# A change to a kernel

A Trainium2 kernel in raw Bass. Each change is traced through the code before it is run; then its result is given, and at the end why.

## The inputs

From the reference program:

~~~python
kernel_name = 'mk_gnn_ffn_d1_gnn_r8_5a1e03'
~~~

The reference program's inputs, by name, type and shape:

~~~text
x: float32 [6250, 256]
src: int32 [206250]
dst: int32 [206250]
L0_gnn_W: float32 [256, 8, 32]
L0_gnn_att_src: float32 [8, 32]
L0_gnn_att_dst: float32 [8, 32]
L0_gnn_bias: float32 [256]
L0_ffn_gate_w: float32 [256, 16]
L0_ffn_gate_b: float32 [16]
L0_ffn_w1: float32 [16, 256, 512]
L0_ffn_b1: float32 [16, 512]
L0_ffn_w2: float32 [16, 512, 256]
L0_ffn_b2: float32 [16, 256]
L0_ffn_gamma: float32 [256]
L0_ffn_beta: float32 [256]
~~~

## The kernel

This version passes the check below. Parts that the changes do not touch are left out, as marked.

~~~python
from contextlib import ExitStack
import concourse.bass as bass
from concourse import mybir
ALU = mybir.AluOpType
ACT = mybir.ActivationFunctionType
AX = mybir.AxisListType
F32 = mybir.dt.float32
BF16 = mybir.dt.bfloat16
I32 = mybir.dt.int32
U32 = mybir.dt.uint32
P = 128
N = 6250
E = 206250
D = 256
H = 8
HD = D // H
NB = (N + P - 1) // P
# ... lines 18 to 22 left out
WCOL = D + 2 * H
# ... lines 24 to 28 left out
GS = 4
W = 64
GW = W // GS
EDGE_PAD = SEG + W
NEG = -1.0e30
MASK = -2.0e30
X = 16
F = 512
FC = F // P
DC = D // P
# ... lines 39 to 43 left out
class Steps:
    def __init__(self, eng, sem, base=0):
        self.eng, self.sem, self.base, self.n = eng, sem, base, 0
    def do(self, ins):
        ins.then_inc(self.sem, 1)
        self.n += 1
    def settle(self):
        after(self.eng, self.sem, self.base + self.n)
def after(eng, sem, value):
    if not isinstance(value, int) or value > 0:
        eng.wait_ge(sem, value)
def peeled(eng, n, body):
    body(0)
    with eng.Fori(1, n) as k:
        body(k)
def alternating(eng, n, body):
    body(0, 0, 0)
    body(1, 1, 0)
    with eng.Fori(1, n // 2) as k:
# ... lines 63 to 66 left out
def cycling(eng, n, ring, body):
    for i in range(ring):
        body(i, i, 0)
    with eng.Fori(1, n // ring) as k:
# ... lines 71 to 74 left out
def gnn_ffn_kernel(nc, x, src, dst, w, att_src, att_dst, bias, gate_w, gate_b, w1, b1, w2, b2, gamma, beta, out):
    src_pad = nc.dram_tensor("src_pad", [E + EDGE_PAD, 1], I32).ap()
    dst_pad = nc.dram_tensor("dst_pad", [E + EDGE_PAD, 1], I32).ap()
    table = nc.dram_tensor("table", [NPAD, TROW], F32).ap()
    records = nc.dram_tensor("records", [NPAD, RROW], F32).ap()
    xy = nc.dram_tensor("xy", [NPAD, 2 * D], F32).ap()
    queue_in = nc.dram_tensor("queue_in", [ROWS, D], F32).ap()
    queue_out = nc.dram_tensor("queue_out", [ROWS, D], F32).ap()
    with ExitStack() as ctx:
        def sb(name, shape, dt=F32):
            return ctx.enter_context(nc.sbuf_tensor(name, shape, dt))
        def sem(name):
            return ctx.enter_context(nc.semaphore(name))
        bank = [ctx.enter_context(nc.psum_tensor(f"bank{i}", [P, 512], F32)) for i in range(8)]
        ident = sb("ident", [P, P])
        upper = sb("upper", [P, P], BF16)
        ones_b = sb("ones_b", [P, P], BF16)
# ... lines 92 to 98 stand in the diff
        share = sb("share", [P, NB, TOP])
        rank = sb("rank", [P, NB, TOP])
        chosen = sb("chosen", [P, X], BF16)
        ids = sb("ids", [P, NB], I32)
        build_graph(nc, ctx, locals())
        attend(nc, ctx, locals())
        experts(nc, ctx, locals())
def build_graph(nc, outer, g):
    x, src, dst, w, att_src, att_dst = (g[k] for k in ("x", "src", "dst", "w", "att_src", "att_dst"))
    src_pad, dst_pad, table, records, queue_in = (g[k] for k in ("src_pad", "dst_pad", "table", "records", "queue_in"))
    ident, upper, ones_b, iota_x, iota_w, eps, plan, arena, rec, bank = (
        g[k] for k in ("ident", "upper", "ones_b", "iota_x", "iota_w", "eps", "plan", "arena", "rec", "bank"))
    EDGE_ROWS = 250
    at = [NB * RROW]
    with ExitStack() as ctx:
        def sb(name, shape, dt=F32):
            return ctx.enter_context(nc.sbuf_tensor(name, shape, dt))
        def sem(name):
            return ctx.enter_context(nc.semaphore(name))
        def spare(words):
            a = arena[:, at[0]:at[0] + words]
            at[0] += words
            assert at[0] <= 2 * W * TROW
# ... lines 122 to 140 left out
        tail_i = sb("tail_i", [1, NSEG], I32)
# ... lines 142 to 144 left out
        seg_at = sb("seg_at", [P, NB], I32)
        seg_row = spare(SRING * SEG).bitcast(I32).rearrange("p (r s) -> p r s", r=SRING)
        junk = spare(2 * SEG).rearrange("p (b s) -> p b s", b=2)
        in_seg = sb("in_seg", [P, NB])
        start = sb("start", [P, NB + 1])
        deg = sb("deg", [P, NB])
        key = sb("key", [P, NB])
        classes = spare(KEYS * NB // 2).bitcast(BF16).rearrange("p (k t) -> p k t", k=KEYS)
        carry = spare(KEYS * NB // 2).bitcast(BF16).rearrange("p (k t) -> p k t", k=KEYS)
        running = spare(KEYS * NB // 2).bitcast(BF16).rearrange("p (k t) -> p k t", k=KEYS)
        count = sb("count", [P, 1])
        count_b = sb("count_b", [P, P])
        upto = sb("upto", [P, 1])
        passed = sb("passed", [P, NB], BF16)
        position = sb("position", [P, NB])
        position_i = sb("position_i", [P, NB], I32)
        deg_max = sb("deg_max", [P, 1])
# ... lines 162 to 167 stand in the diff
        zrow = sb("zrow", [P, EDGE_PAD], I32)
        zeros = spare(2 * D)
        x_loaded = sem("x_loaded")
        w_loaded = sem("w_loaded")
        tail_loaded = sem("tail_loaded")
        edges_padded = sem("edges_padded")
        pads_ready = sem("pads_ready")
        pool_made = sem("pool_made")
        vec = sem("vec")
        vec_b = sem("vec_b")
        scratch_stored = sem("scratch_stored")
        tail_row_ready = sem("tail_row_ready")
        tail_spread = sem("tail_spread")
        seg_found = sem("seg_found")
        seg_gathered = [sem(f"seg_gathered{i}") for i in range(SRING)]
# ... lines 183 to 258 left out
        def _(pool):
            own = Steps(pool, pool_made)
            own.do(nc.gpsimd.memset(ident[:], 0.0))
# ... lines 262 to 265 left out
            own.do(nc.gpsimd.affine_select(out=ident[:], in_=ident[:], compare_op=ALU.not_equal, fill=1.0, base=0,
# ... lines 267 to 276 left out
            own.do(nc.gpsimd.iota(iota_w[:], [[1, W]], base=0, channel_multiplier=0, allow_small_or_imprecise_dtypes=True))
# ... lines 278 to 302 left out
        def _(dve):
# ... lines 304 to 309 left out
            own.do(nc.vector.memset(start[:, NB:NB + 1], float(E)))
# ... lines 311 to 325 left out
            nc.vector.tensor_scalar(seg_at[:], full_seg[:], float(SEG), None, ALU.mult).then_inc(seg_found, 1)
            dve.wait_ge(w_loaded, 16 * (DC + 2))
            for c in range(DC):
                for i in range(2):
                    dve.wait_ge(w_ready, 2 * c)
                    own.do(nc.vector.tensor_tensor(watt[:, i, :], w_sb[:, c, 0:D], att[:, i, :], ALU.mult))
# ... lines 332 to 337 left out
            def normalise(k):
# ... lines 339 to 343 left out
                steps.do(nc.vector.tensor_tensor(gap[:], stats[:, :, 1], stats[:, :, 4], ALU.subtract))
                steps.do(nc.vector.tensor_tensor(spread[:], stats[:, :, 2], stats[:, :, 5], ALU.add))
                steps.settle()
                steps.do(nc.vector.tensor_tensor(gap[:], gap[:], gap[:], ALU.mult))
                steps.do(nc.vector.tensor_scalar(mean[:], mean[:], 0.5, None, ALU.mult))
                steps.settle()
                nc.vector.scalar_tensor_tensor(out=spread[:], in0=gap[:], scalar=D / 4.0, in1=spread[:],
                                               op0=ALU.mult, op1=ALU.add).then_inc(var_ready, 1)
# ... lines 352 to 354 left out
                for j in range(B1):
                    after(dve, xn_turned, (k - 1) * B1 + j + 1)
                    nc.vector.tensor_scalar(xn[:, j, :], rec[:, bass.ds(k * B1 + j, 1), 0:D].rearrange("p o d -> p (o d)"),
                                            mean[:, j:j + 1], rstd[:, j:j + 1], ALU.subtract, ALU.mult
# ... lines 359 to 369 left out
            nc.vector.scalar_tensor_tensor(out=start[:, 0:NB], in0=full_seg[:], scalar=float(SEG), in1=in_seg[:],
                                           op0=ALU.mult, op1=ALU.add).then_inc(start_ready, 1)
            dve.wait_ge(start_ready, 1)
            dve.wait_ge(end_spread, 1)
            own.do(nc.vector.tensor_tensor(deg[:], ps_small[:, 0:NB], start[:, 0:NB], ALU.subtract))
            own.settle()
            own.do(nc.vector.tensor_scalar(key[:], deg[:], float(KEYS - 1), -1.0, ALU.min, ALU.mult))
            nc.vector.tensor_reduce(deg_max[:], deg[:], AX.X, ALU.max).then_inc(max_ready, 1)
            own.settle()
            own.do(nc.vector.tensor_scalar(key[:], key[:], float(KEYS - 1), None, ALU.add))
            own.do(nc.vector.tensor_copy(rec[:, :, C_START:C_START + 1].bitcast(I32), start[:, 0:NB].unsqueeze(2)))
# ... lines 381 to 386 left out
            nc.vector.tensor_tensor_scan(running.rearrange("p k t -> p (k t)"), carry.rearrange("p k t -> p (k t)"),
                                         classes.rearrange("p k t -> p (k t)"), 0.0, ALU.mult, ALU.add
# ... lines 389 to 397 left out
            for t in range(NB):
                dve.wait_ge(ranked, t + 1)
                if t >= 2:
                    dve.wait_ge(rank_read, t - 1)
                nc.vector.tensor_tensor_reduce(junk[:, t % 2, 0:KEYS], ps_rank[t % 2][:, 0:KEYS], classes[:, :, t], 1.0, 0.0,
                                               ALU.mult, ALU.add, position[:, t:t + 1]).then_inc(rank_read, 1)
                if t % B1 == B1 - 1:
                    dve.wait_ge(rank_read, t + 1)
                    nc.vector.tensor_copy(position_i[:, t - B1 + 1:t + 1], position[:, t - B1 + 1:t + 1]).then_inc(position_ready, 1)
            dve.wait_ge(max_turned, 1)
            own.do(nc.vector.tensor_reduce(deg_top[:], ps_tail[0:1, 0:P], AX.X, ALU.max))
            dve.wait_ge(blocks_counted, 1)
            own.do(nc.vector.tensor_scalar(k_max[:], ps_small[0:1, 128:128 + NB], -1.0, float(KEYS - 1), ALU.mult, ALU.add))
            own.settle()
            own.do(nc.vector.tensor_scalar(k_hit[:], k_max[:], float(KEYS - 1), deg_top[:, 0:1], ALU.is_ge, ALU.mult))
# ... lines 413 to 436 stand in the diff
            act.wait_ge(pool_made, POOL_MADE)
            def move_out(k):
                act.wait_ge(var_ready, k + 1)
                nc.scalar.activation(std[:], spread[:], ACT.Sqrt, bias=eps[:, 0:1], scale=1.0 / D).then_inc(std_ready, 1)
                for j in range(B1):
                    t = k * B1 + j
                    act.wait_ge(xn_turned, t + 1)
                    nc.scalar.copy(xnT[:, j % 2, :, :].rearrange("p c n -> p (c n)"), ps_turn[j % 2][:, 0:D]).then_inc(xnT_ready, 1)
                    act.wait_ge(projected, t + 1)
                    after(act, h_stored[j], k * 16)
                    nc.scalar.copy(rec[:, bass.ds(t, 1), C_ADST:C_ADST + H].rearrange("p o h -> p (o h)"),
                                   ps_proj[j % 2][:, TROW:WCOL]).then_inc(adst_ready, 1)
                    nc.scalar.copy(hrow[:, j, :], ps_proj[j % 2][:, 0:TROW]).then_inc(hrow_ready, 1)
            peeled(nc.scalar, NB // B1, move_out)
        @block.tensor
        def _(pe):
# ... lines 453 to 456 left out
            def project(k):
                def turn(j):
                    pe.wait_ge(xn_ready, k * B1 + j + 1)
                    after(pe, xnT_ready, k * B1 + (j - 1 if j else -1))
                    for c in range(DC):
                        last = nc.tensor.transpose(ps_turn[j % 2][:, c * P:(c + 1) * P], xn[:, j, c * P:(c + 1) * P], ident[:])
                    last.then_inc(xn_turned, 1)
                turn(0)
                for j in range(B1):
# ... lines 466 to 469 left out
                    for c in range(DC):
                        last = nc.tensor.matmul(ps_proj[j % 2][:, 0:WCOL], xnT[:, j % 2, c, :], w_sb[:, c, :],
                                                start=(c == 0), stop=(c == DC - 1))
                    last.then_inc(projected, 1)
# ... lines 474 to 478 left out
            for t in range(NB):
                last = nc.tensor.matmul(ps_small[:, 64:65], classes[:, :, t], ones_b[:, 0:1], start=(t == 0), stop=(t == NB - 1))
            last.then_inc(counted, 1)
# ... lines 482 to 495 left out
            nc.tensor.transpose(ps_tail[0:1, 0:P], deg_max[:], ident[:]).then_inc(max_turned, 1)
def attend(nc, outer, g):
    src_pad, table, records, xy = (g[k] for k in ("src_pad", "table", "records", "xy"))
    bias, gate_w, gate_b = (g[k] for k in ("bias", "gate_w", "gate_b"))
    ident, upper, ones_b, iota_x, iota_w, eps, plan, arena, bank = (
        g[k] for k in ("ident", "upper", "ones_b", "iota_x", "iota_w", "eps", "plan", "arena", "bank"))
    pick, share, rank, chosen, ids = (g[k] for k in ("pick", "share", "rank", "chosen", "ids"))
    MOST_GROUPS = (E + GS - 1) // GS
    MOST_WINDOWS = (MOST_GROUPS + GW - 1) // GW
    MOST_BEFORE = E // GS + 2 * NB
    MOST_SLOTS = E + 2 * NB
# ... lines 507 to 510 left out
    with ExitStack() as ctx:
        def sb(name, shape, dt=F32):
            return ctx.enter_context(nc.sbuf_tensor(name, shape, dt))
        def sem(name):
            return ctx.enter_context(nc.semaphore(name))
        rows = [arena[:, i * W * TROW:(i + 1) * W * TROW].rearrange("p (s r) -> p s r", r=TROW) for i in range(2)]
        recb = sb("recb", [P, 2, RROW])
        starts = sb("starts", [P, NB], I32)
        win_at = sb("win_at", [P, 2], I32)
        win_was = sb("win_was", [P, 2], I32)
        win_next = sb("win_next", [P, 2], I32)
        shift = sb("shift", [P, 2], I32)
        nbr = sb("nbr", [P, 2, W], I32)
        logit = sb("logit", [P, W, H])
        prob = sb("prob", [P, W, H])
        mask = sb("mask", [P, W])
# ... lines 527 to 545 left out
        score = sb("score", [P, X])
        best = sb("best", [P, 8])
        best_i = sb("best_i", [P, 8], U32)
        best_f = sb("best_f", [P, TOP])
        gap = sb("gap2", [P, 1])
        ratio = sb("ratio", [P, 1])
        pick_now = sb("pick_now", [P, TOP, X])
        rank_now = sb("rank_now", [P, TOP])
        both = sb("both", [P, X], BF16)
        junk = sb("junk2", [P, TOP, X])
        consts = sem("consts")
        shift_made = sem("shift_made")
        own_pool = [sem(f"own_pool{p}") for p in range(2)]
        starts_loaded = sem("starts_loaded")
        rec_loaded = [sem(f"rec_loaded{p}") for p in range(2)]
# ... lines 561 to 566 stand in the diff
        probs_ready = [sem(f"probs_ready{p}") for p in range(2)]
        win_steps = [sem(f"win_steps{p}") for p in range(2)]
        blk_steps = sem("blk_steps")
        gate_steps = sem("gate_steps")
        mean_ready = sem("mean_ready")
        squared = sem("squared")
        std_ready = sem("std_ready2")
        y_ready = sem("y_ready")
        y_turned = sem("y_turned")
        yT_ready = sem("yT_ready")
        scored = sem("scored")
        gap_ready = sem("gap_ready")
        ratio_ready = sem("ratio_ready")
        both_ready = sem("both_ready")
        queued = sem("queued")
        xy_stored = [sem(f"xy_stored{p}") for p in range(2)]
        ps_sum = [bank[0], bank[1]]
        ps_y = bank[2]
        ps_gate = bank[3]
# ... lines 586 to 599 stand in the diff
        block = ctx.enter_context(nc.Block())
        @block.sync
        def _(sp):
            with nc.allow_non_contiguous_dma(reason="one word of each record"):
                sp.dma_start(starts[:].unsqueeze(2), records[:, C_START:C_START + 1].bitcast(I32).rearrange("(b p) o -> p b o", p=P)
                             ).then_inc(starts_loaded, 16)
            sp.dma_start(bias_b[:], bias.rearrange("(o d) -> o d", o=1).partition_broadcast(P)).then_inc(consts, 16)
            sp.dma_start(gate_bb[:], gate_b.rearrange("(o d) -> o d", o=1).partition_broadcast(P)).then_inc(consts, 16)
            sp.dma_start(gate_sb[:], gate_w.rearrange("(c p) x -> p c x", p=P)).then_inc(consts, 16)
            def load(b, p, k):
                after(sp, y_ready, b - 1)
                sp.dma_start(recb[:, p, :], records[bass.ds(b * P, P), :]).then_inc(rec_loaded[p], 16)
                if not (isinstance(b, int) and b < 2):
                    sp.dma_start(xy[bass.ds(b * P - 2 * P, P), :], xy_out[:, p, :]).then_inc(xy_stored[p], 16)
            alternating(sp, NB, load)
# ... lines 615 to 620 left out
        def _(pool):
            def fetch_nbrs(p, steps, b):
                at = win_next[:, p:p + 1] if b is None else starts[:, bass.ds(b, 1)]
                steps.settle()
                steps.do(nc.gpsimd.tensor_tensor(win_at[:, p:p + 1], at, shift[:, 0:1], ALU.add))
                steps.settle()
                steps.do(nc.gpsimd.tensor_tensor(win_was[:, p:p + 1], win_at[:, p:p + 1], shift[:, 0:1], ALU.add))
                nc.gpsimd.indirect_dma_start(nbr[:, p, :], None, src_pad[:, :],
                                             bass.IndirectOffsetOnAxis(ap=win_at[:, p:p + 1], axis=0),
                                             bounds_check=E, oob_is_err=False).then_inc(nbr_loaded[p], 16)
            pool.wait_ge(blk_steps, 2)
            nc.gpsimd.memset(shift[:, 0:1], 0).then_inc(shift_made, 1)
            nc.gpsimd.memset(shift[:, 1:2], W).then_inc(shift_made, 1)
            nc.gpsimd.memset(nbr[:, :, :], 0).then_inc(shift_made, 1)
            pool.wait_ge(shift_made, 3)
# ... lines 636 to 650 stand in the diff
                    def slot(s):
                        nc.gpsimd.indirect_dma_start(rows[p][:, s, :], None, table[:, :],
                                                     bass.IndirectOffsetOnAxis(ap=nbr[:, p, s:s + 1], axis=0)
                                                     ).then_inc(rows_gathered[p], 16)
                    slot(0)
                    for s in range(1, W):
                        if s == GS and not (isinstance(b, int) and b == NB - 1):
                            with nc.gpsimd.If(w < 1):
                                q = 1 - p
# ... lines 660 to 667 stand in the diff
                            slot(s)
            alternating(nc.gpsimd, NB, gather)
        @block.vector
        def _(dve):
            for p in range(2):
                nc.vector.memset(rows[p][:, :, D:TROW], 0.0).then_inc(blk_steps, 1)
            nc.vector.memset(chosen[:], 0.0).then_inc(blk_steps, 1)
            dve.wait_ge(blk_steps, 3)
            for p in range(2):
                nc.vector.sem_inc(sum_taken[p], 1)
            dve.wait_ge(consts, 48)
            def gate_pick(b):
                steps = Steps(dve, gate_steps, b * GATE_STEPS)
                dve.wait_ge(scored, b + 1)
                steps.do(nc.vector.tensor_tensor(score[:], ps_gate[:, 0:X], gate_bb[:], ALU.add))
# ... lines 683 to 686 left out
                nc.vector.tensor_tensor(gap[:], best[:, 1:2], best[:, 0:1], ALU.subtract).then_inc(gap_ready, 1)
# ... lines 688 to 697 left out
                steps.do(nc.vector.tensor_scalar(gap[:], ratio[:], 1.0, None, ALU.add))
                steps.settle()
                steps.do(nc.vector.reciprocal(share[:, bass.ds(b, 1), 0:1].rearrange("p o x -> p (o x)"), gap[:]))
                steps.settle()
                steps.do(nc.vector.tensor_tensor(share[:, bass.ds(b, 1), 1:2].rearrange("p o x -> p (o x)"), ratio[:],
                                                 share[:, bass.ds(b, 1), 0:1].rearrange("p o x -> p (o x)"), ALU.mult))
                return steps
            def gate_rank(b, steps):
                dve.wait_ge(queued, b + 1)
                for c in range(TOP):
                    steps.do(nc.vector.tensor_tensor_reduce(
                        junk[:, c, :], ps_rank[:, 0:X], pick_now[:, c, :], 1.0, 0.0, ALU.mult, ALU.add, rank_now[:, c:c + 1]))
                steps.do(nc.vector.tensor_tensor(chosen[:], chosen[:], both[:], ALU.add))
                steps.settle()
                steps.do(nc.vector.tensor_copy(rank[:, bass.ds(b, 1), :].rearrange("p o x -> p (o x)"), rank_now[:]))
# ... lines 713 to 721 stand in the diff
                blk.do(nc.vector.memset(top[:], NEG))
                blk.do(nc.vector.memset(denom[:], 0.0))
                blk.do(nc.vector.memset(acc[:], 0.0))
                blk.do(nc.vector.tensor_copy(left[:], recb[:, p, C_DEG:C_DEG + 1]))
# ... lines 726 to 732 stand in the diff
                    win.do(nc.vector.tensor_tensor(logit[:], rows[p][:, :, D:TROW],
                                                   recb[:, p, C_ADST:C_ADST + H].unsqueeze(1).to_broadcast([P, W, H]), ALU.add))
                    win.do(nc.vector.tensor_scalar(mask[:], iota_w[:], left[:, 0:1], MASK, ALU.is_ge, ALU.mult))
                    win.settle()
                    win.do(nc.vector.scalar_tensor_tensor(out=logit[:], in0=logit[:], scalar=SLOPE, in1=logit[:],
                                                          op0=ALU.mult, op1=ALU.max))
                    win.settle()
                    win.do(nc.vector.tensor_tensor(logit[:], logit[:], mask[:].unsqueeze(2).to_broadcast([P, W, H]), ALU.add))
                    win.settle()
                    win.do(nc.vector.tensor_reduce(top_new[:], logit[:].rearrange("p s h -> p h s"), AX.X, ALU.max))
                    win.settle()
                    win.do(nc.vector.tensor_tensor(top_new[:], top_new[:], top[:], ALU.max))
                    win.settle()
                    nc.vector.tensor_tensor(drop[:], top[:], top_new[:], ALU.subtract).then_inc(logits_ready[p], 1)
                    nc.vector.tensor_tensor(logit[:], logit[:], top_new[:].unsqueeze(1).to_broadcast([P, W, H]),
                                            ALU.subtract).then_inc(logits_ready[p], 1)
                    win.do(nc.vector.tensor_scalar(left[:], left[:], float(-W), None, ALU.add))
                    dve.wait_ge(logits_ready[p], (seen + 1) * 2)
                    win.do(nc.vector.tensor_copy(top[:], top_new[:]))
                    dve.wait_ge(probs_ready[p], (seen + 1) * 2)
                    win.do(nc.vector.tensor_reduce(dsum[:], prob[:].rearrange("p s h -> p h s"), AX.X, ALU.add))
                    win.do(nc.vector.tensor_tensor(denom[:], denom[:], fade[:], ALU.mult))
                    win.do(nc.vector.tensor_tensor(acc[:].rearrange("p (h d) -> p h d", h=H), acc[:].rearrange("p (h d) -> p h d", h=H),
                                                   fade[:].unsqueeze(2).to_broadcast([P, H, HD]), ALU.mult))
                    win.settle()
                    win.do(nc.vector.tensor_tensor(denom[:], denom[:], dsum[:], ALU.add))
                    with nc.vector.Fori(0, n) as i:
                        i = i.with_bounds(min_val=0, max_val=GW - 1)
                        slots = rows[p][:, bass.ds(i * GS, GS), 0:D].rearrange("p s (h d) -> p s h d", h=H)
                        nc.vector.tensor_tensor(slots, slots, prob[:, bass.ds(i * GS, GS), :].unsqueeze(3).to_broadcast([P, GS, H, HD]),
                                                ALU.mult).then_inc(weighted[p], 1)
# ... lines 764 to 771 stand in the diff
                    win.settle()
                    assert win.n == WINDOW_STEPS, win.n
                    nc.vector.sem_inc(sum_taken[p], 1)
                blk.do(nc.vector.tensor_scalar(denom[:], denom[:], 1e-16, None, ALU.add))
                blk.settle()
                blk.do(nc.vector.reciprocal(denom[:], denom[:]))
                blk.settle()
                a3 = acc[:].rearrange("p (h d) -> p h d", h=H)
                blk.do(nc.vector.tensor_tensor(a3, a3, denom[:].unsqueeze(2).to_broadcast([P, H, HD]), ALU.mult))
                blk.settle()
                blk.do(nc.vector.tensor_tensor(acc[:], acc[:], bias_b[:], ALU.add))
                blk.settle()
                after(dve, xy_stored[p], 16 * k)
                blk.do(nc.vector.scalar_tensor_tensor(out=xy_out[:, p, 0:D], in0=acc[:], scalar=0.0, in1=recb[:, p, 0:D],
                                                      op0=ALU.max, op1=ALU.add, accum_out=total[:]))
                blk.settle()
                nc.vector.tensor_scalar(neg_mean[:], total[:], -1.0 / D, None, ALU.mult).then_inc(mean_ready, 1)
# ... lines 789 to 794 left out
                nc.vector.tensor_scalar(xy_out[:, p, D:2 * D], xy_out[:, p, 0:D], neg_mean[:, 0:1], rstd[:, 0:1],
                                        ALU.add, ALU.mult).then_inc(y_ready, 1)
                dve.wait_ge(y_ready, b + 1)
                assert blk.n == BLOCK_STEPS, blk.n
            alternating(nc.vector, NB, attend_block)
            gate_rank(NB - 1, gate_pick(NB - 1))
        @block.scalar
        def _(act):
            def gate(b):
                act.wait_ge(y_turned, b + 1)
                nc.scalar.copy(yT[:].rearrange("p c n -> p (c n)"), ps_y[:, 0:D]).then_inc(yT_ready, 1)
            def gate_exp(b):
                act.wait_ge(gap_ready, b + 1)
                nc.scalar.activation(ratio[:], gap[:], ACT.Exp).then_inc(ratio_ready, 1)
# ... lines 809 to 815 stand in the diff
                    nc.scalar.activation(fade[:], drop[:], ACT.Exp).then_inc(probs_ready[p], 1)
                    nc.scalar.activation(prob[:], logit[:], ACT.Exp).then_inc(probs_ready[p], 1)
                    if not (isinstance(b, int) and b == 0):
                        with nc.scalar.If(w < 1):
                            gate_exp(b - 1)
                act.wait_ge(mean_ready, (b + 1) * 2)
                nc.scalar.activation(square[:], xy_out[:, p, 0:D], ACT.Square, bias=neg_mean[:, 0:1],
                                     accum_out=sq_sum[:]).then_inc(squared, 1)
                act.wait_ge(squared, b + 1)
                nc.scalar.activation(std[:], sq_sum[:], ACT.Sqrt, bias=eps[:, 0:1], scale=1.0 / D).then_inc(std_ready, 1)
            alternating(nc.scalar, NB, exps)
            gate(NB - 1)
            gate_exp(NB - 1)
        @block.tensor
        def _(pe):
            for p in range(2):
                nc.tensor.sem_inc(summed[p], 1)
            pe.wait_ge(consts, 48)
            def gate(b, p):
                pe.wait_ge(y_ready, b + 1)
                for c in range(DC):
                    last = nc.tensor.transpose(ps_y[:, c * P:(c + 1) * P], xy_out[:, p, D + c * P:D + (c + 1) * P], ident[:])
                last.then_inc(y_turned, 1)
                pe.wait_ge(yT_ready, b + 1)
                for c in range(DC):
                    last = nc.tensor.matmul(ps_gate[:, 0:X], yT[:, c, :], gate_sb[:, c, :], start=(c == 0), stop=(c == DC - 1))
                last.then_inc(scored, 1)
            def places(b):
                pe.wait_ge(both_ready, b + 1)
                nc.tensor.matmul(ps_rank[:, 0:X], upper[:], both[:], start=True, stop=False)
                nc.tensor.matmul(ps_rank[:, 0:X], ones_b[:], chosen[:], start=False, stop=True).then_inc(queued, 1)
# ... lines 847 to 854 stand in the diff
                    pe.wait_ge(sum_taken[p], w + windows_before + 1)
                    def group(i, start):
                        pe.wait_ge(weighted[p], g0 + i + 1)
                        for c in range(0, GS, 2):
# ... lines 859 to 869 stand in the diff
            gate(NB - 1, (NB - 1) % 2)
            places(NB - 1)
def experts(nc, outer, g):
    w1, b1, w2, b2, gamma, beta, out = (g[k] for k in ("w1", "b1", "w2", "b2", "gamma", "beta", "out"))
    xy, queue_in, queue_out = (g[k] for k in ("xy", "queue_in", "queue_out"))
    ident, ones_b, eps, arena, bank = (g[k] for k in ("ident", "ones_b", "eps", "arena", "bank"))
    pick, share, rank, chosen, ids = (g[k] for k in ("pick", "share", "rank", "chosen", "ids"))
    YRING = 4
    STAGES = 2
    RING = 4
    JOIN_STEPS = 2
    with ExitStack() as ctx:
        def sb(name, shape, dt=F32):
            return ctx.enter_context(nc.sbuf_tensor(name, shape, dt))
        def sem(name):
            return ctx.enter_context(nc.semaphore(name))
# ... lines 886 to 895 left out
        blocks_i = sb("blocks_i", [P, X], I32)
# ... lines 897 to 901 left out
        owner = sb("owner", [1, FB], I32)
        slot_f = sb("slot_f", [P, TOP, NB])
        slot = sb("slot", [P, TOP, NB], I32)
        y_ring = sb("y_ring", [P, YRING, D])
# ... lines 906 to 914 left out
        through = taken[0:1, :, :, :].rearrange("o r c d -> o (r c d)")[:, 0:FB * X].rearrange("o (j x) -> o j x", x=X)
# ... lines 916 to 930 left out
        y_loaded = [sem(f"y_loaded{i}") for i in range(YRING)]
        dispatched = [sem(f"dispatched{i}") for i in range(YRING)]
# ... lines 933 to 954 left out
        def stepping(eng, n, step):
            first = STAGES + 2
            inside = lambda j: isinstance(j, int) and 0 <= j < n
# ... lines 958 to 960 left out
            with eng.Fori(0, pairs) as k:
# ... lines 962 to 965 left out
        def expert_of(eng, j):
            return eng.value_load(owner[0:1, bass.ds(j, 1)], min_val=0, max_val=X - 1)
        block = ctx.enter_context(nc.Block())
        @block.sync
        def _(sp):
# ... lines 971 to 975 left out
            for b in range(NB):
                if b >= YRING:
                    sp.wait_ge(dispatched[b % YRING], 16 * TOP * (b // YRING))
                sp.dma_start(y_ring[:, b % YRING, :], xy[b * P:(b + 1) * P, D:2 * D]).then_inc(y_loaded[b % YRING], 16)
            for i in range(YRING):
                sp.wait_ge(dispatched[i], 16 * TOP * ((NB + YRING - 1 - i) // YRING))
# ... lines 982 to 991 left out
        def _(pool):
# ... lines 993 to 995 left out
            for b in range(NB):
                pool.wait_ge(y_loaded[b % YRING], 16 * (b // YRING + 1))
                for c in range(TOP):
                    nc.gpsimd.indirect_dma_start(queue_in[:, :], bass.IndirectOffsetOnAxis(ap=slot[:, c, b:b + 1], axis=0),
                                                 y_ring[:, b % YRING, :], None).then_inc(dispatched[b % YRING], 16)
# ... lines 1001 to 1026 left out
        def _(dve):
# ... lines 1028 to 1034 left out
            steps.do(nc.vector.tensor_scalar(blocks_i[:], length[:], float(P - 1), None, ALU.add))
            steps.settle()
            steps.do(nc.vector.tensor_scalar(blocks_i[:], blocks_i[:], P.bit_length() - 1, None, ALU.arith_shift_right))
# ... lines 1038 to 1040 left out
            steps.do(nc.vector.tensor_tensor_scan(ends[:], row_x[:], blocks_f[:], 0.0, ALU.mult, ALU.add))
            steps.settle()
            steps.do(nc.vector.tensor_tensor(base[:], ends[:], blocks_f[:], ALU.subtract))
            steps.settle()
            steps.do(nc.vector.tensor_scalar(base[:], base[:], float(P), None, ALU.mult))
            for c in range(TOP):
                steps.settle()
                steps.do(nc.vector.tensor_tensor(picked[:], pick[:, c, :, :], base[:].unsqueeze(1).to_broadcast([P, NB, X]), ALU.mult))
# ... lines 1049 to 1060 left out
            nc.vector.tensor_scalar(owner[:], owner_f[:], float(X - 1), None, ALU.min).then_inc(owners_ready, 1)
# ... lines 1062 to 1064 left out
            def step(s, p, at_hand):
# ... lines 1066 to 1072 left out
                if at_hand(j):
# ... lines 1074 to 1076 left out
                    if not (isinstance(j, int) and j < 2):
# ... lines 1078 to 1081 left out
            def join(b, p, k):
# ... lines 1083 to 1085 left out
                one.do(nc.vector.scalar_tensor_tensor(out=joined[:, p, :], in0=taken[:, p, 0, :],
                                                      scalar=share[:, bass.ds(b, 1), 0:1].rearrange("p o c -> p (o c)"),
                                                      in1=xy_in[:, p, D:2 * D], op0=ALU.mult, op1=ALU.add))
                one.settle()
                one.do(nc.vector.scalar_tensor_tensor(out=joined[:, p, :], in0=taken[:, p, 1, :],
                                                      scalar=share[:, bass.ds(b, 1), 1:2].rearrange("p o c -> p (o c)"),
                                                      in1=joined[:, p, :], op0=ALU.mult, op1=ALU.add, accum_out=total[:, p:p + 1]))
                one.settle()
                nc.vector.sem_inc(join_read, 1)
                nc.vector.tensor_scalar(neg_mean[:, p:p + 1], total[:, p:p + 1], -1.0 / D, None, ALU.mult).then_inc(mean_ready, 1)
            def norm(b, p, k):
# ... lines 1097 to 1100 left out
                two.do(nc.vector.tensor_scalar(joined[:, p, :], joined[:, p, :], neg_mean[:, p:p + 1], rstd[:, p:p + 1],
                                               ALU.add, ALU.mult))
                two.settle()
                two.do(nc.vector.tensor_tensor(joined[:, p, :], joined[:, p, :], gamma_b[:], ALU.mult))
                two.settle()
                two.do(nc.vector.tensor_tensor(joined[:, p, :], joined[:, p, :], beta_b[:], ALU.add))
                two.settle()
                after(dve, final_stored[p], k * 16)
                nc.vector.tensor_tensor(final[:, p, :], joined[:, p, :], xy_in[:, p, 0:D], ALU.add).then_inc(final_ready, 1)
            join(0, 0, 0)
            def both(b, p, k):
                if not (isinstance(b, int) and b == NB - 1):
                    join(b + 1, (p + 1) % RING, k + (p + 1) // RING)
                norm(b, p, k)
            cycling(nc.vector, NB, RING, both)
# ... lines 1116 to 1121 stand in the diff
            def step(s, p, at_hand):
                j = s
                if at_hand(j):
                    act.wait_ge(x_turned, j + 1)
                    after(act, up_done, j - 1)
                    nc.scalar.copy(xT[:, p, :, :].rearrange("p c n -> p (c n)"), ps_x[p][:, 0:D]).then_inc(xT_ready, 1)
                j = s - 1
                if at_hand(j):
                    e = expert_of(act, j)
                    act.wait_ge(up_done, j + 1)
                    after(act, down_done, j - 1)
                    for c in range(FC):
                        last = nc.scalar.activation(hT[:, 1 - p, c, :], ps_up[1 - p][:, c * P:(c + 1) * P], ACT.Relu,
                                                    bias=b1_cols[:, bass.ds(e * FC + c, 1)])
                    last.then_inc(hT_ready, 1)
# ... lines 1137 to 1147 left out
        def _(pe):
            pe.wait_ge(small_loaded, 64)
            nc.tensor.transpose(ps_x[0][:, 0:X * FC], b1_rows[:], ident[0:X * FC, 0:X * FC]).then_inc(b1_turned, 1)
# ... lines 1151 to 1154 left out
            def step(s, p, at_hand):
                j = s
                if at_hand(j):
                    k = s // 2 if isinstance(s, int) else s >> 1
                    pe.wait_ge(in_loaded[p], (k + 1) * 16)
                    after(pe, xT_ready, j - 1)
                    for c in range(DC):
                        last = nc.tensor.transpose(ps_x[p][:, c * P:(c + 1) * P], rows_in[:, p, c * P:(c + 1) * P], ident[:])
                    last.then_inc(x_turned, 1)
                j = s - 1
                if at_hand(j):
# ... lines 1166 to 1168 left out
                    for f in range(FC):
                        for c in range(DC):
                            last = nc.tensor.matmul(ps_up[1 - p][:, f * P:(f + 1) * P],
                                                    w1_now[:, 1 - p, c, f * P:(f + 1) * P],
                                                    xT[:, 1 - p, c, :], start=(c == 0), stop=(c == DC - 1))
                    last.then_inc(up_done, 1)
                j = s - STAGES
                if at_hand(j):
# ... lines 1177 to 1179 left out
                    for c in range(FC):
                        last = nc.tensor.matmul(ps_down[p][:, 0:D], hT[:, p, c, :],
                                                w2_sb[:, bass.ds(e, 1), c, :].rearrange("p o d -> p (o d)"),
                                                start=(c == 0), stop=(c == FC - 1))
                    last.then_inc(down_done, 1)
# ... lines 1185 to 1202 left out
~~~

## The check

Each version is built for the chip and then run in the instruction-level simulator with its race detector on. The run must end, and the outputs must be finite and agree with the reference within bounds. A version can fail by a data race, a semaphore race, a deadlock, NaN or inf, wrong values, a read of memory that it has not written, or a refusal by the build. The simulator fills memory that was never written with NaN and refuses most reads of bytes that still belong to an earlier tile.

## Change 1, to the kernel above

~~~diff
--- before.py
+++ after.py
@@ -92,7 +92,7 @@
         iota_x = sb("iota_x", [P, X])
         iota_w = sb("iota_w", [P, W])
         eps = sb("eps", [P, 1])
-        plan = sb("plan", [1, 7, NB], I32)
+        plan = sb("plan", [1, 4, NB], I32)
         arena = sb("arena", [P, 2 * W * TROW])
         rec = arena[:, 0:NB * RROW].rearrange("p (b r) -> p b r", r=RROW)
         pick = sb("pick", [P, TOP, NB, X])
@@ -162,6 +162,7 @@
         deg_top = sb("deg_top", [1, 1])
         k_max = sb("k_max", [1, NB])
         k_hit = sb("k_hit", [1, NB])
+        plan_i = sb("plan_i", [1, 4, NB], I32)
         plan_f = sb("plan_f", [1, 3, NB])
         plan_t = sb("plan_t", [1, 3, NB])
         row_one = sb("row_one", [1, NB])
@@ -413,24 +414,25 @@
             own.settle()
             own.do(nc.vector.tensor_tensor(k_max[:], k_max[:], k_hit[:], ALU.max))
             own.settle()
-            own.do(nc.vector.tensor_scalar(plan[:, 2, :], k_max[:], 1.0, None, ALU.max))
-            own.do(nc.vector.tensor_scalar(plan[:, 6, :], k_max[:], float(GS - 1), float(GS), ALU.add, ALU.max))
-            own.settle()
-            own.do(nc.vector.tensor_scalar(plan[:, 0, :], plan[:, 6, :], GS.bit_length() - 1, None, ALU.arith_shift_right))
-            own.settle()
-            own.do(nc.vector.tensor_scalar(plan[:, 6, :], plan[:, 0, :], float(GW - 1), None, ALU.add))
-            own.do(nc.vector.tensor_scalar(plan[:, 2, 0:2], plan[:, 0, 0:2], float(GS), None, ALU.mult))
-            own.settle()
-            own.do(nc.vector.tensor_scalar(plan[:, 1, :], plan[:, 6, :], GW.bit_length() - 1, None, ALU.arith_shift_right))
-            own.settle()
-            own.do(nc.vector.tensor_copy(plan_f[:], plan[:, 0:3, :]))
+            own.do(nc.vector.tensor_scalar(plan_i[:, 2, :], k_max[:], 1.0, None, ALU.max))
+            own.do(nc.vector.tensor_scalar(plan_i[:, 3, :], k_max[:], float(GS - 1), float(GS), ALU.add, ALU.max))
+            own.settle()
+            own.do(nc.vector.tensor_scalar(plan_i[:, 0, :], plan_i[:, 3, :], GS.bit_length() - 1, None, ALU.arith_shift_right))
+            own.settle()
+            own.do(nc.vector.tensor_scalar(plan_i[:, 3, :], plan_i[:, 0, :], float(GW - 1), None, ALU.add))
+            own.do(nc.vector.tensor_scalar(plan_i[:, 2, 0:2], plan_i[:, 0, 0:2], float(GS), None, ALU.mult))
+            own.settle()
+            own.do(nc.vector.tensor_scalar(plan_i[:, 1, :], plan_i[:, 3, :], GW.bit_length() - 1, None, ALU.arith_shift_right))
+            own.settle()
+            own.do(nc.vector.tensor_copy(plan_f[:], plan_i[:, 0:3, :]))
+            own.do(nc.vector.tensor_copy(plan[:, 0, :], plan_i[:, 2, :]))
             own.settle()
             for i in range(3):
                 for p in range(2):
                     own.do(nc.vector.tensor_tensor_scan(plan_t[:, i, p::2], row_one[:, p::2], plan_f[:, i, p::2], 0.0,
                                                         ALU.mult, ALU.add))
             own.settle()
-            own.do(nc.vector.tensor_tensor(plan[:, 3:6, :], plan_t[:], plan_f[:], ALU.subtract))
+            own.do(nc.vector.tensor_tensor(plan[:, 1:4, :], plan_t[:], plan_f[:], ALU.subtract))
             own.settle()
         @block.scalar
         def _(act):
@@ -561,6 +563,7 @@
         nbr_loaded = [sem(f"nbr_loaded{p}") for p in range(2)]
         rows_gathered = [sem(f"rows_gathered{p}") for p in range(2)]
         weighted = [sem(f"weighted{p}") for p in range(2)]
+        group_summed = [sem(f"group_summed{p}") for p in range(2)]
         summed = [sem(f"summed{p}") for p in range(2)]
         sum_taken = [sem(f"sum_taken{p}") for p in range(2)]
         logits_ready = [sem(f"logits_ready{p}") for p in range(2)]
@@ -586,14 +589,20 @@
         ps_rank = bank[4]
         def entry(eng, q, b, high):
             return eng.value_load(plan[0:1, q, bass.ds(b, 1)], min_val=1, max_val=high)
+        def slots_of(eng, b):
+            return entry(eng, 0, b, MOST_SLOTS)
+        def groups_for(eng, slots):
+            return eng.snap((slots + (GS - 1)) >> (GS.bit_length() - 1), min_val=1, max_val=MOST_GROUPS)
+        def windows_for(eng, slots):
+            return eng.snap((slots + (W - 1)) >> (W.bit_length() - 1), min_val=1, max_val=MOST_WINDOWS)
         def before(eng, q, b, high):
-            return 0 if isinstance(b, int) and b < 2 else entry(eng, 3 + q, b, high)
-        def groups_of(eng, b):
-            return entry(eng, 0, b, MOST_GROUPS), before(eng, 0, b, MOST_BEFORE)
-        def windows_of(eng, b):
-            return entry(eng, 1, b, MOST_WINDOWS), before(eng, 1, b, MOST_BEFORE)
-        def slots_of(eng, b):
-            return entry(eng, 2, b, MOST_SLOTS), before(eng, 2, b, MOST_SLOTS)
+            return 0 if isinstance(b, int) and b < 2 else entry(eng, q, b, high)
+        def groups_before_of(eng, b):
+            return before(eng, 1, b, MOST_BEFORE)
+        def windows_before_of(eng, b):
+            return before(eng, 2, b, MOST_BEFORE)
+        def slots_before_of(eng, b):
+            return before(eng, 3, b, MOST_SLOTS)
         def part_in(eng, total, w, size):
             rest = eng.snap(total - w * size)
             return eng.snap((rest - (rest > size) * (rest - size)) & (2 * size - 1), min_val=1, max_val=size)
@@ -636,15 +645,15 @@
             pool.wait_ge(starts_loaded, 16)
             fetch_nbrs(0, Steps(pool, own_pool[0]), 0)
             def gather(b, p, k):
-                groups, groups_before = groups_of(pool, b)
-                windows, windows_before = windows_of(pool, b)
-                slots, slots_before = slots_of(pool, b)
+                slots = slots_of(pool, b)
+                windows_before, slots_before = windows_before_of(pool, b), slots_before_of(pool, b)
+                windows = windows_for(pool, slots)
                 with nc.gpsimd.Fori(0, windows) as w:
                     with nc.gpsimd.If(w > 0):
                         pool.wait_ge(rows_gathered[p], (w * W + slots_before) * 16)
                         fetch_nbrs(p, Steps(pool, own_pool[p], (w + windows_before) * POOL_STEPS), None)
                     pool.wait_ge(nbr_loaded[p], (w + windows_before + 1) * 16)
-                    pool.wait_ge(summed[p], w * GW + groups_before + 1)
+                    pool.wait_ge(summed[p], w + windows_before + 1)
                     nc.gpsimd.tensor_tensor(win_next[:, p:p + 1], win_at[:, p:p + 1], shift[:, 1:2], ALU.add
                                             ).then_inc(own_pool[p], 1)
                     rest = pool.snap(slots - w * W)
@@ -660,8 +669,8 @@
                                 if isinstance(b, int) and b == 0:
                                     fetch_nbrs(q, Steps(pool, own_pool[q]), 1)
                                 else:
-                                    slots_q = before(pool, 2, b + 1, MOST_SLOTS)
-                                    windows_q = before(pool, 1, b + 1, MOST_BEFORE)
+                                    slots_q = slots_before_of(pool, b + 1)
+                                    windows_q = windows_before_of(pool, b + 1)
                                     pool.wait_ge(rows_gathered[q], slots_q * 16)
                                     fetch_nbrs(q, Steps(pool, own_pool[q], windows_q * POOL_STEPS), b + 1)
                         with nc.gpsimd.If(rest > s):
@@ -713,9 +722,9 @@
                 steps.settle()
                 assert steps.n == GATE_STEPS, steps.n
             def attend_block(b, p, k):
-                groups, groups_before = groups_of(dve, b)
-                windows, windows_before = windows_of(dve, b)
-                slots, slots_before = slots_of(dve, b)
+                slots = slots_of(dve, b)
+                windows_before, slots_before = windows_before_of(dve, b), slots_before_of(dve, b)
+                windows, groups = windows_for(dve, slots), groups_for(dve, slots)
                 blk = Steps(dve, blk_steps, b * BLOCK_STEPS + 3)
                 gate = None
                 dve.wait_ge(rec_loaded[p], 16 * (k + 1))
@@ -726,7 +735,6 @@
                 with nc.vector.Fori(0, windows) as w:
                     n = part_in(dve, groups, w, GW)
                     seen = dve.snap(w + windows_before)
-                    g0 = dve.snap(w * GW + groups_before)
                     win = Steps(dve, win_steps[p], seen * WINDOW_STEPS)
                     blk.settle()
                     dve.wait_ge(rows_gathered[p], (part_in(dve, slots, w, W) + w * W + slots_before) * 16)
@@ -764,8 +772,7 @@
                     if not (isinstance(b, int) and b == 0):
                         with nc.vector.If(w < 1):
                             gate = gate_pick(b - 1)
-                    dve.wait_ge(weighted[p], g0 + n)
-                    dve.wait_ge(summed[p], g0 + n + 1)
+                    dve.wait_ge(summed[p], seen + 2)
                     win.do(nc.vector.tensor_tensor(acc[:], acc[:], ps_sum[p][:, 0:D], ALU.add))
                     win.settle()
                     win.do(nc.vector.tensor_tensor(acc[:], acc[:], ps_sum[p][:, D:2 * D], ALU.add))
@@ -809,7 +816,7 @@
             def exps(b, p, k):
                 if not (isinstance(b, int) and b == 0):
                     gate(b - 1)
-                windows, windows_before = windows_of(act, b)
+                windows, windows_before = windows_for(act, slots_of(act, b)), windows_before_of(act, b)
                 with nc.scalar.Fori(0, windows) as w:
                     seen = act.snap(w + windows_before)
                     act.wait_ge(logits_ready[p], (seen + 1) * 2)
@@ -847,8 +854,9 @@
             def sums(b, p, k):
                 if not (isinstance(b, int) and b == 0):
                     gate(b - 1, 1 - p)
-                groups, groups_before = groups_of(pe, b)
-                windows, windows_before = windows_of(pe, b)
+                slots = slots_of(pe, b)
+                groups_before, windows_before = groups_before_of(pe, b), windows_before_of(pe, b)
+                windows, groups = windows_for(pe, slots), groups_for(pe, slots)
                 with nc.tensor.Fori(0, windows) as w:
                     n = part_in(pe, groups, w, GW)
                     g0 = pe.snap(w * GW + groups_before)
@@ -859,11 +867,13 @@
                             last = nc.tensor.matmul(ps_sum[p][:, :].rearrange("p (s d) -> p s d", s=2), ident[:],
                                                     rows[p][:, bass.ds(i * GS + c, 2), 0:D],
                                                     start=(start and c == 0), stop=True, skip_group_check=True)
-                        last.then_inc(summed[p], 1)
+                        last.then_inc(group_summed[p], 1)
                     group(0, True)
                     with nc.tensor.If(n > 1):
                         with nc.tensor.Fori(1, n) as i:
                             group(i.with_bounds(min_val=1, max_val=GW - 1), False)
+                    pe.wait_ge(group_summed[p], g0 + n)
+                    nc.tensor.sem_inc(summed[p], 1)
                 if not (isinstance(b, int) and b == 0):
                     places(b - 1)
             alternating(nc.tensor, NB, sums)
@@ -1116,6 +1126,9 @@
         @block.scalar
         def _(act):
             for e in range(X):
+                b = e * NB // X
+                if e > 0:
+                    act.wait_ge(y_loaded[b % YRING], 16 * (b // YRING + 1))
                 nc.scalar.dma_start(w1_sb[:, e, :, :], w1[e, :, :].rearrange("(c p) f -> p c f", p=P)).then_inc(weights_loaded, 16)
                 nc.scalar.dma_start(w2_sb[:, e, :, :], w2[e, :, :].rearrange("(c p) d -> p c d", p=P)).then_inc(weights_loaded, 16)
             act.wait_ge(b1_ready, 1)
~~~

### Trace

1. Hunks in order.
 - `plan` shrinks from `[1, 7, NB]` to `[1, 4, NB]` I32.
 - New `plan_i` `[1, 4, NB]` I32 in `build_graph`.
 - The plan arithmetic moves to `plan_i`. A copy puts slots in `plan[:, 0]`, and the prefixes go to `plan[:, 1:4]`.
 - New semaphores `group_summed[0..1]`.
 - New helpers `groups_for`, `windows_for` and three `*_before_of`; `slots_of` now returns one value.
 - Pool `gather`: plan reads change; the `summed` wait now counts windows; the prefetch uses the new helpers.
 - DVE `attend_block`: plan reads change; `g0` goes; the `weighted` wait goes; `summed` is waited at `seen + 2`.
 - ACT `exps`: plan reads change.
 - PE `sums`: matmuls raise `group_summed`; one wait and a `sem_inc(summed)` close each window.
 - Experts ACT: weight loads for e > 0 wait on `y_loaded`.

2. Space. `plan` goes from 7 * 49 * 4 = 1372 to 784 bytes, and `plan_i` adds 784 during `build_graph`. The peak there grows by 196 bytes, and `attend` and `experts` lose 588. The total cannot be formed because allocations are left out; the growth is small.

3. Is every `plan_i` byte written before it is read? Row 2 (from `k_max`) and row 3 are written, then settle. Row 0 reads row 3, then settle. Row 3 is overwritten from row 0 and `plan_i[:, 2, 0:2]` from row 0, then settle. Row 1 reads row 3, then settle. `plan_f` copies rows 0 to 2, and `plan[:, 0, :]` copies row 2 beside it. Two reads of row 2 do not conflict, and outputs differ. Each dependent pair has `own.settle()` between, which matters since the Trainium skill (VectorE) says the drain does not make a same-engine read-after-write safe.

4. The added `own.do` raises the count on `own`'s semaphore by one. It comes after every earlier step in that body, and `settle` uses `self.n`, so the later settles follow. The last write is `plan[:, 1:4, :]` from two `[1, 3, NB]` tiles; three rows match three rows. A final settle follows, so `plan` is complete before the next block reads it.

5. Row mapping. `plan_f` holds groups, windows, slots; the exclusive prefixes therefore sit in rows 1, 2, 3. `groups_before_of` reads 1, `windows_before_of` 2, `slots_before_of` 3, and `slots_of` row 0. The old index `3 + q` is gone from `before`. All agree.

6. Do recomputed counts equal the prefixed ones? Old groups: max(k + 3, 4) >> 2. New: (max(k, 1) + 3) >> 2. For k = 0 both are 1; k = 5 gives 2 and 2; k = 64 gives 16 and 16. For blocks 0 and 1 slots is groups * 4, and (4g + 3) >> 2 = g. Windows: (g + 15) >> 4 against (slots + 63) >> 6. k = 64: 1 and 1; k = 65: g = 17, 2 and 2. The nested ceilings are equal.

7. Bounds. `slots` may be declared up to 206250 + 98 = 206348, so the group expression reaches 51587 while `MOST_GROUPS` is 51563; the window expression reaches 3225 against 3223. Is a narrowing `snap` legal? `part_in` already narrows `& (2 * size - 1)` to `max_val=size` with the same call. Real values stay within the limits, since a block cannot have more than E slots beyond group rounding, and its groups are at most ceil(E/4). The low ends are 1 and 1. A right shift of a run-time value also appears as `s >> 1`.

8. PE window protocol, parity p. At the start `summed` = 1, `group_summed` = 0. Take block 0 with 20 groups: window 0 has n = 16, g0 = 0. Sixteen groups raise `group_summed` to 16; the wait is 0 + 16; `summed` becomes 2. Window 1: g0 = 16, n = 4, wait 20, `summed` = 3. Block 2: `groups_before` = 20, `windows_before` = 2, so g0 = 20 and the next value reached matches. With n = 1 the inner `If` is skipped and the wait is g0 + 1. The last block, 48, takes its prefixes from blocks 0, 2, ..., 46 in the same way.

9. Could the new `sem_inc` fire before the matmuls land? The skill (PSUM) warns that an increment on a trailing sequencer instruction is no completion signal. Here `pe.wait_ge(group_summed[p], g0 + n)` stands before it, and `group_summed` is attached to each group's last matmul, so it counts completion; matmuls complete in program order (TensorE). The increment is safe.

10. DVE: `summed >= seen + 2`. For window 0 of block 0 that is 2, reached only after step 8's first increment. In block 2, seen = 2, so 4. It reads `ps_sum[p]` afterwards, then settles and raises `sum_taken`; the PE's next window waits `w + windows_before + 1`. Bank reuse stays ordered.

11. What did the removed `weighted` wait protect? It proved that DVE's in-place multiplies of `rows[p]` and their reads of `prob` had ended. The PE waits `weighted[p], g0 + i + 1` for every i before the matmul, then `group_summed`, then raises `summed`. DVE's wait thus still implies all n multiplies. ACT rewrites `prob` only after the next `logits_ready`, which DVE raises after that wait. The ordering is kept transitively.

12. Pool: `summed >= w + windows_before + 1` before gathering over `rows[p]`. First window: 1, met by the initial increment. Window 1: 2, after all matmuls of window 0. Logit reads of the `D:TROW` columns precede `weighted` through `win.settle()`, so they are also covered. For block 2, window 0 with 2 windows earlier the value is 3, matching step 8. The prefetch wait uses `slots_before_of(pool, b + 1)`, the same prefix as formerly; b = 1 gives an integer 2 and reads the plan.

13. Names. In `attend_block`, `slots` is rebound to an AP inside the inner `Fori`; `groups`, `windows` and the `part_in` call of the `rows_gathered` wait use it earlier, so the rebinding does no harm. No printed DVE or Pool line still uses `g0` or `groups_before`.

14. Deadlock in attention? The PE waits on its own matmuls, which wait on `weighted` and, before the window's first, on `sum_taken`, which DVE raises once it has taken the window before; DVE issues all n multiplies before it waits on `summed`. `gate_pick(b - 1)` needs `scored`, issued by the PE before its windows. No cycle.

15. Experts: b = e * 49 // 16 gives 3, 6, 9, ..., 45 for e = 1 to 15. For b = 45 the semaphore is `y_loaded[1]`, value 16 * 12 = 192; loads 1, 5, ..., 45 are twelve, so 192 is reached. SP reissues a slot only after `dispatched`, which follows Pool's wait for that slot, so two loads never share one semaphore in flight. A late ACT wait sees only a larger value.

16. Can this new wait close a cycle? SP needs `dispatched` from Pool; Pool needs `y_loaded` and the slots made by DVE. The printed DVE slot steps name no ACT product. The PE lines 1151 to 1154 and DVE lines 1028 to 1040 are left out, so a wait on `weights_loaded` or on an ACT result before dispatch cannot be excluded there; no printed line shows one. The weights still raise `weights_loaded` as before, only later.

17. Weighing. Counts, rows and semaphore values agree for first, middle and last trips. The riskiest new access is the DVE read of `ps_sum` and the Pool rewrite of `rows` on a sequencer-raised `summed`; `pe.wait_ge(group_summed[p], g0 + n)` closes both. The residual doubt is the unseen start of the experts block. The forecast is a pass.

Verdict before the run: it passes the check (chance of passing: 87 in 100).

### Result

The version passed the check.

## Why change 1 passed

A near version failed with a data race:

~~~text
PsumBankConflict: PSUM bank conflict (core 0): DVE READ(bank0) and the earlier PE WRITE(bank0) both use PSUM bank 0, partitions 0-31, and nothing orders them: the earlier instruction is PE instruction #427 and engine DVE is only synchronized with PE instructions through #397.
Prior Instruction I-6120 :  PE Matmult out=[dt.float32@bank0_set:[[512, 128], [1, 512]]] in=[dt.float32@arena_set:R[PE_tmp_6118][[33792, 128], [264, 2], [1, 256]], dt.float32@ident_set:[[128, 128], [1, 128]]] start_tensor_calc=False stop_tensor_calc=True tile_size=(128, 128) tile_position=(0, 0) 
[cut]
~~~

From that version to this one:

~~~diff
--- before.py
+++ after.py
@@ -564,4 +564,5 @@
         rows_gathered = [sem(f"rows_gathered{p}") for p in range(2)]
         weighted = [sem(f"weighted{p}") for p in range(2)]
+        group_summed = [sem(f"group_summed{p}") for p in range(2)]
         summed = [sem(f"summed{p}") for p in range(2)]
         sum_taken = [sem(f"sum_taken{p}") for p in range(2)]
@@ -864,11 +865,13 @@
                         pe.wait_ge(weighted[p], g0 + i + 1)
                         for c in range(0, GS, 2):
-                            nc.tensor.matmul(ps_sum[p][:, :].rearrange("p (s d) -> p s d", s=2), ident[:],
+                            last = nc.tensor.matmul(ps_sum[p][:, :].rearrange("p (s d) -> p s d", s=2), ident[:],
                                                     rows[p][:, bass.ds(i * GS + c, 2), 0:D],
                                                     start=(start and c == 0), stop=True, skip_group_check=True)
+                        last.then_inc(group_summed[p], 1)
                     group(0, True)
                     with nc.tensor.If(n > 1):
                         with nc.tensor.Fori(1, n) as i:
                             group(i.with_bounds(min_val=1, max_val=GW - 1), False)
+                    pe.wait_ge(group_summed[p], g0 + n)
                     nc.tensor.sem_inc(summed[p], 1)
                 if not (isinstance(b, int) and b == 0):
~~~

The risk lies in how `summed[p]` is raised. It used to be attached to each group's last matmul; now one `nc.tensor.sem_inc(summed[p], 1)` closes a window, and DVE reads `ps_sum[p]` after `dve.wait_ge(summed[p], seen + 2)`. A `sem_inc` of its own follows issue, not completion: the Trainium skill's PSUM page says a sequencer increment can fire while the matmul is still in flight, and that the increment belongs on the producing instruction.

The version keeps that rule by `last.then_inc(group_summed[p], 1)` on each group's last matmul and `pe.wait_ge(group_summed[p], g0 + n)` before the `sem_inc`. `group_summed[p]` starts at 0 and grows by one per group, so `g0 + n` is met only when the window's last group has completed. Matmuls complete in program order, so the earlier ones are covered.

The near version has the same `sem_inc` without those two lines. Its message names a DVE read of bank0 and PE instruction #427, a `Matmult` into `bank0_set`, with DVE synchronized only through #397. The DVE instruction is not named; likely it is the add of `ps_sum[p]` into `acc`. Pool's `summed` wait before it refills `rows[p]` rests on the same `sem_inc`; the message shown does not report a fault there.

On a chip. No chip run of this version is shown, and a pass in the simulator leaves that open.

The trace in hindsight. The forecast was right. Step 9 decided it: it asked whether the `sem_inc` could fire early and closed that with the attached `group_summed` increment and the wait. Steps 8 and 10 supplied the values: 16, then 20, with `summed` at 2, then 3, and DVE waiting for 4 in block 2. Step 16 counts DVE lines 1028 to 1040 as all left out while 1035 to 1037 are printed. Step 16 rested on left-out lines at the start of `experts`; the pass settles that the new `y_loaded` waits close no cycle in the simulated run. It also settles that the build accepts the narrowing `snap` calls of step 7.

To carry over. When a completion increment moves from a matmul to a standalone `sem_inc` on the same engine, check that between the last matmul and the `sem_inc` there stands either a wait that implies that matmul's completion (for example on a semaphore attached to that matmul, with a value that only that matmul's completion can reach), or an explicit drain.
